# A change to a kernel

A Trainium2 kernel in raw Bass. Each change is traced through the code before it is run; then its result is given, and at the end why.

## The inputs

From the reference program:

~~~python
kernel_name = 'mk_gnn_ffn_d2_gnn_r32_b5c84f'
~~~

The reference program's inputs, by name, type and shape:

~~~text
x: float32 [10000, 512]
src: int32 [5000]
dst: int32 [5000]
edge_type_2: int32 [5000]
edge_weight1: float32 [5000, 1]
L0_gnn_basis1: float32 [30, 512, 512]
L0_gnn_att1: float32 [2, 30]
L0_gnn_gate_w1: float32 [2, 512, 1]
L0_gnn_root1: float32 [512, 512]
L0_gnn_bias1: float32 [512]
L0_gnn_basis2: float32 [30, 512, 512]
L0_gnn_att2: float32 [2, 30]
L0_gnn_gate_w2: float32 [2, 512, 1]
L0_gnn_root2: float32 [512, 512]
L0_gnn_bias2: float32 [512]
L0_ffn_gate_w: float32 [512, 16]
L0_ffn_w1: float32 [16, 512, 64]
L0_ffn_b1: float32 [16, 64]
L0_ffn_w2: float32 [16, 64, 512]
L0_ffn_b2: float32 [16, 512]
L0_ffn_sw1: float32 [512, 64]
L0_ffn_sb1: float32 [64]
L0_ffn_sw2: float32 [64, 512]
L0_ffn_sb2: float32 [512]
L1_gnn_eps: float32 [4]
L1_gnn_We: float32 [4, 1, 512]
L1_gnn_be: float32 [4, 512]
L1_gnn_W1: float32 [4, 512, 512]
L1_gnn_b1: float32 [4, 512]
L1_gnn_gamma: float32 [4, 512]
L1_gnn_beta: float32 [4, 512]
L1_gnn_W2: float32 [4, 512, 512]
L1_gnn_b2: float32 [4, 512]
L1_ffn_w_up: float32 [64, 512]
L1_ffn_w_down: float32 [512, 64]
~~~

## The kernel

This version passes the check below. Parts that the changes do not touch are left out, as marked.

~~~python
import concourse.bass as bass
from concourse import mybir
from concourse.alu_op_type import AluOpType as ALU
from contextlib import ExitStack, contextmanager
F32, F32R, BF16 = mybir.dt.float32, mybir.dt.float32r, mybir.dt.bfloat16
I32, U32 = mybir.dt.int32, mybir.dt.uint32
ACT = mybir.ActivationFunctionType
AX = mybir.AxisListType
P = 128
N, D, E = 10000, 512, 5000
KC = D // P
RELATIONS, BASES = 2, 30
EXPERTS, HID = 16, 64
CAP = 625
LAYERS = 4
GROUP = 256
TILES = GROUP // P
NG = -(-N // GROUP)
REST = N - (NG - 1) * GROUP
ET = -(-E // P)
EP = ET * P
# ... lines 22 to 27 stand in the diff
QT = 4
QGROUPS = LTILES // QT
NO_ROW = float(1 << 20)
def wait(eng, sem, value):
    if not isinstance(value, int) or value > 0:
        eng.wait_ge(sem, value)
def pipeline(eng, stages, count=NG, short_last=True, ways=2):
    deepest = max(lag for lag, _ in stages)
    first = deepest + ways
# ... lines 37 to 51 left out
def static_pipeline(stages, count):
    for r in range(count + max(lag for lag, _ in stages)):
        for lag, step in stages:
            if 0 <= r - lag < count:
                step(r - lag)
# ... lines 57 to 59 left out
        eng.nop(nofuse=True)
# ... lines 61 to 64 left out
def rows(dram, g, last):
    if last:
        return dram[g * GROUP:g * GROUP + REST, :].rearrange("(t p) d -> p t d", t=1)
    return dram[bass.ds(g * GROUP, GROUP), :].rearrange("(t p) d -> p t d", p=P)
def part(tile, last):
    return tile[0:REST, 0:1, :] if last else tile[:, :, :]
class Core:
    BANK, INDEXED = 56, 10
    def __init__(self, nc):
        self.nc = nc
        self.sems = [nc.alloc_semaphore(name=f"phase_sem{i}") for i in range(self.BANK)]
# ... lines 76 to 78 left out
    def span(names, sems):
        first = sems[names[0]].num
# ... lines 81 to 92 left out
            def sbuf(n, shape, dt=F32):
                return memory.enter_context(self.nc.sbuf_tensor(f"{name}_{n}", shape, dt))
# ... lines 95 to 108 left out
def row_stats(eng, s, g, x, bn, mv, last, negated=None):
# ... lines 110 to 121 left out
    eng.tensor_scalar(mv[0:n, 0:k, 1], mv[0:n, 0:k, 1], EPS, None, ALU.add).then_inc(s["var"], 1)
# ... lines 123 to 126 left out
    eng.tensor_tensor(rs[0:n, 0:k], mv[0:n, 0:k, 1], half[0:n, 0:k], ALU.pow).then_inc(s["rstd"], 1)
# ... lines 128 to 136 left out
EDGE_ROWS, LAST = 64 + ET, 64
# ... lines 138 to 153 left out
        self.table = [nc.dram_tensor(f"edge_table{k}", (EP, 4), F32).ap() for k in range(KEYS)]
# ... lines 155 to 163 left out
PARTS = ("hi", "lo")
# ... lines 165 to 174 left out
    W = 4
# ... lines 176 to 185 left out
        hl = sbuf("hl", [P, KEYS, 2, ET])
# ... lines 187 to 201 left out
        shift = sbuf("shift", [ET, EDGE_ROWS])
# ... lines 203 to 212 left out
        bn = [sbuf(f"bn{q}", [P, TILES, 6]) for q in range(W)]
        mv = [sbuf(f"mv{q}", [P, TILES, 2]) for q in range(W)]
        rs, ng, nb = ([sbuf(f"{n}{q}", [P, TILES]) for q in range(W)] for n in ("rs", "ng", "nb"))
        ld, st = [s[f"ld{q}"] for q in range(W)], [s[f"st{q}"] for q in range(2)]
# ... lines 217 to 240 left out
        last = lambda g: g == NG - 1
# ... lines 242 to 263 left out
                    eng.tensor_tensor(nb[q][0:n, 0:k], ng[q][0:n, 0:k], rs[q][0:n, 0:k], ALU.mult).then_inc(s["nb"], 1)
# ... lines 265 to 282 left out
                def load(g):
                    q = g % W
                    if g == W - 1:
                        eng.wait_ge(s["zdone"], 16)
                    wait(eng, s["norm"], g - W + 1)
                    eng.dma_start(part(x[q], last(g)), rows(rows_in, g, last(g))).then_inc(ld[q], 16)
# ... lines 289 to 559 left out
        def sbuf(n, shape, dt=F32):
            return nc.alloc_sbuf_tensor(f"cst_{n}", shape, dt)
        self.half = sbuf("half", [P, KC])
        self.ident = sbuf("ident", [P, P])
# ... lines 564 to 567 left out
        self.before = early_sbuf("before", [P, P])
        self.after = early_sbuf("after", [P, P])
# ... lines 570 to 582 left out
class Split:
    def __init__(self, s, raw, value, hi, lo):
        self.s, self.raw, self.value, self.hi, self.lo = s, raw, value, hi, lo
    def load(self, eng):
        eng.dma_start(self.raw[:, :, :], self.value).then_inc(self.s["w"], 16)
    def high(self, eng):
        eng.wait_ge(self.s["w"], 16)
        eng.activation(self.hi[:, :, :], self.raw[:, :, :], ACT.Copy).then_inc(self.s["whi"], 1)
    def low(self, eng):
        eng.wait_ge(self.s["whi"], 1)
        eng.tensor_tensor(self.lo[:, :, :], self.raw[:, :, :], self.hi[:, :, :].bitcast(F32), ALU.subtract).then_inc(self.s["wlo"], 1)
# ... lines 594 to 596 left out
    eng.matmul(out, a_hi, b_hi, start=start, stop=False)
    eng.matmul(out, a_lo, b_hi, start=False, stop=False)
    return eng.matmul(out, a_hi, b_lo, start=False, stop=stop)
def relation_phase(core, cst, ed, table, gate_w, weights, bias, root):
    nc = core.nc
    W = 4
# ... lines 603 to 622 left out
        split = Split(s, sbuf("root_raw", [P, KC, D]), *root)
# ... lines 624 to 630 left out
        ga, st = [s[f"swg{q}"] for q in range(W)], [s[f"st{q}"] for q in range(W)]
# ... lines 632 to 683 left out
                    eng.tensor_tensor(xl[q][:, :], x[q][:, :], xh[q][:, :].bitcast(F32), ALU.subtract).then_inc(s["lo"], 1)
# ... lines 685 to 702 left out
                def low(t, h, q, last):
                    eng.wait_ge(s["pth"], t + 1)
                    eng.tensor_tensor(ptl[q % 2][:, :, :, :], A[q % 2][:, :, :, :], pth[q % 2][:, :, :, :].bitcast(F32),
                                      ALU.subtract).then_inc(s["ptl"], 1)
# ... lines 707 to 726 left out
                def high(t, h, q, last):
                    eng.wait_ge(s["A"], t + 1)
                    wait(eng, s["B"], t - 1)
                    eng.activation(pth[q % 2][:, :, :, :], A[q % 2][:, :, :, :], ACT.Copy).then_inc(s["pth"], 1)
# ... lines 731 to 754 left out
def root_phase(core, cst, ed, rows_in, root, half, rows_out, skip=None, normed=None, attr=None, fetch=None):
    nc = core.nc
    fin = skip is not None
    R, S = 4, 3
# ... lines 759 to 762 left out
        xin = [sbuf(f"xin{q}", [P, TILES, D]) for q in range(R)]
        agg = [sbuf(f"agg{q}", [P, TILES, D]) for q in range(R)]
# ... lines 765 to 768 left out
        nrm = [sbuf(f"nrm{q}", [P, TILES, D]) for q in range(S)] if fin else None
        bn, mv = [sbuf(f"bn{q}", [P, TILES, 6]) for q in range(S)], [sbuf(f"mv{q}", [P, TILES, 2]) for q in range(S)]
        rs, ng, nb = ([sbuf(f"{n}{q}", [P, TILES]) for q in range(S)] for n in ("rs", "ng", "nb"))
        T = [psum(f"T{q}", [P, KC, GROUP]) for q in range(2)]
        O = [psum(f"O{q}", [P, TILES, D]) for q in range(2)]
        ld, lx = [s[f"ld{q}"] for q in range(R)], [s[f"lx{q}"] for q in range(R)]
# ... lines 775 to 781 left out
        st, sn = [s[f"st{q}"] for q in range(S)], [s[f"sn{q}"] for q in range(S)]
        last = lambda g: g == NG - 1
# ... lines 784 to 787 left out
                def load(g):
                    q = g % R
                    wait(eng, s["T"], g - R + 1)
                    eng.dma_start(part(xin[q], last(g)), rows(rows_in, g, last(g))).then_inc(ld[q], 16)
                    if fetch and g == NG // 2:
                        load_weights(eng, *fetch, s["wld"])
                    if fin:
                        wait(eng, s["y"], g - R + 1)
                        eng.dma_start(part(skp[q], last(g)), rows(skip, g, last(g))).then_inc(lx[q], 16)
# ... lines 797 to 845 left out
                    eng.tensor_tensor(nb[q][0:n, 0:k], ng[q][0:n, 0:k], rs[q][0:n, 0:k], ALU.mult).then_inc(s["nb"], 1)
# ... lines 847 to 849 left out
                def high(g):
                    split_hi(eng, s, g, g % 2, last(g), T, xh)
# ... lines 852 to 874 left out
                def low(g):
                    split_lo(eng, s, g, g % 2, last(g), T, xh, xl)
# ... lines 877 to 897 left out
                        eng.tensor_copy(a_hi[j][:, :], a_in[j][:, :]).then_inc(s["at"], 1)
# ... lines 899 to 918 left out
    eng.tensor_tensor(xl[q][:, :, 0:w], T[q][:, :, 0:w], xh[q][:, :, 0:w].bitcast(F32), ALU.subtract).then_inc(s["lo"], 1)
# ... lines 920 to 923 left out
SL = CAP // TPE
ST = EXPERTS * TPE
BLOCK = 125
NB = N // BLOCK
# ... lines 928 to 932 left out
    M = HID + EXPERTS
    W = 4
# ... lines 935 to 942 left out
        xin, rsd, y = (ring(n, [P, TILES, D], ways=W) for n in ("xin", "rsd", "y"))
# ... lines 944 to 953 left out
        T = [psum(f"T{t}", [P, KC, P]) for t in range(TILES)]
# ... lines 955 to 958 left out
        ld, lr, st = ([s[f"{n}{q}"] for q in range(W)] for n in ("ld", "lr", "st"))
        last = lambda g: g == NG - 1
# ... lines 961 to 979 left out
                def load(g):
                    wait(eng, s["T"], turned(g - W) if g >= W else 0)
                    eng.dma_start(part(xin[g % W], last(g)), rows(rows_in, g, last(g))).then_inc(ld[g % W], 16)
# ... lines 983 to 1041 left out
                def high(g):
                    q = g % 2
                    wait(eng, s["hm"], g - 1)
                    for t, n in tiles(g):
                        eng.wait_ge(s["T"], turned(g - 1) + t + 1 if g else t + 1)
                        eng.activation(xh[q][:, :, t * P:t * P + n], T[t][:, :, 0:n], ACT.Copy).then_inc(s["hi"], 1)
                    if g == 0:
                        eng.wait_ge(s["w"], 80)
                        eng.activation(w1h[:, :, :], w1r[:, :, :], ACT.Copy)
                        eng.activation(w2h[:, :], w2r[:, :], ACT.Copy).then_inc(s["whi"], 1)
# ... lines 1052 to 1082 left out
                def low(g):
                    q = g % 2
                    for t, n in tiles(g):
                        ts = slice(t * P, t * P + n)
                        eng.wait_ge(s["hi"], turned(g - 1) + t + 1 if g else t + 1)
                        eng.tensor_tensor(xl[q][:, :, ts], T[t][:, :, 0:n], xh[q][:, :, ts].bitcast(F32), ALU.subtract).then_inc(s["lo"], 1)
                    if g == 0:
                        eng.wait_ge(s["whi"], 1)
                        eng.tensor_tensor(w1l[:, :, :], w1r[:, :, :], w1h[:, :, :].bitcast(F32), ALU.subtract)
                        eng.tensor_tensor(w2l[:, :], w2r[:, :], w2h[:, :].bitcast(F32), ALU.subtract).then_inc(s["wlo"], 1)
# ... lines 1093 to 1147 left out
        before = sbuf("before", [P, 1])
        last = sbuf("last", [P, LINE // BLOCK])
# ... lines 1150 to 1211 left out
                eng.tensor_tensor_scan(scan[:, :], eq[:, :], eq[:, :], 0.0, ALU.add, ALU.bypass).then_inc(s["sc"], 1)
# ... lines 1213 to 1233 left out
def routed_phase(core, cst, rows_in, w1, b1, w2, b2, table, ends, routed):
    nc = core.nc
    R = 3
    K = HID + 1
    WIDE = 2 * BLOCK + 1
    HALF = SL * TPE // 2 + 2 - SL * TPE // 2 % 2
    names = ("w0 w1 whi wlo tab0 tab ends io base first hot look line cnt tok T hi lo hm act gh gl one O ev swg0 swg1 swg2 sws")
    with core.phase("routed", names) as (s, sbuf, psum):
# ... lines 1242 to 1260 left out
        T = [psum(f"T{j}", [P, KC, P]) for j in range(2)]
# ... lines 1262 to 1268 left out
        with nc.Block() as block:
# ... lines 1270 to 1307 left out
            def _(eng):
# ... lines 1309 to 1316 left out
                def turn_and_down(r):
                    e, f = r - 2, r - 3
                    for i in span:
# ... lines 1320 to 1326 left out
                        if 0 <= f < EXPERTS:
# ... lines 1328 to 1330 left out
                            cols = slice(i * SL, (i + 1) * SL)
                            three(eng, O[n % 2][:, :], gh_f[:, cols], gl_f[:, cols], w2h[q][:, :], w2l[q][:, :], True, True).then_inc(s["O"], 1)
                def up(e):
# ... lines 1334 to 1337 left out
                    for b in range(2):
                        cols = slice(b * HALF, (b + 1) * HALF)
# ... lines 1340 to 1353 left out
            def _(eng):
# ... lines 1355 to 1366 left out
                def high(e):
                    wait(eng, s["hm"], e - 1)
                    for i in span:
                        n = e * TPE + i
                        eng.wait_ge(s["T"], n + 1)
                        eng.activation(xh[e % 2][:, :, i * SL:(i + 1) * SL], T[n % 2][:, :, 0:SL], ACT.Copy).then_inc(s["hi"], 1)
# ... lines 1373 to 1386 left out
            def _(eng):
# ... lines 1388 to 1407 left out
                    eng.tensor_tensor(w1l[q][:, :, :], w1r[q][:, :, :], w1h[q][:, :, :].bitcast(F32), ALU.subtract).then_inc(s["wlo"], 1)
                    eng.wait_ge(s["whi"], e * 2 + 2)
                    eng.tensor_tensor(w2l[q][:, :], w2r[q][:, :], w2h[q][:, :].bitcast(F32), ALU.subtract).then_inc(s["wlo"], 1)
                def low_and_weigh(r):
                    e, f = r - 2, r - 3
                    for i in span:
                        if 0 <= e < EXPERTS:
                            n = e * TPE + i
                            cols = slice(i * SL, (i + 1) * SL)
# ... lines 1417 to 1423 left out
                            eng.tensor_scalar(res[i][f % 2][:, :], O[n % 2][:, :], score[:, n:n + 1], None, ALU.mult).then_inc(s["ev"], 1)
# ... lines 1425 to 1444 left out
def layer_of(a, layer):
    v = a[bass.ds(layer, 1)]
    names = " ".join("abc"[:len(a.shape) - 1])
    return v.rearrange(f"one {names} -> (one {names.split()[0]}) {' '.join(names.split()[1:])}")
def message_phase(core, ed, table, layer, weight, ident, half, normal):
    nc = core.nc
# ... lines 1451 to 1463 stand in the diff
        x = [sbuf(f"x{q}", [P, D]) for q in range(R)]
        z = [sbuf(f"z{q}", [P, D]) for q in range(2)]
# ... lines 1466 to 1469 left out
        bn, mv = sbuf("bn", [P, ET, 6]), sbuf("mv", [P, ET, 2])
        rs, nb = sbuf("rs", [P, ET]), sbuf("nb", [P, ET])
# ... lines 1472 to 1474 left out
        ga, st = [s[f"swg{q}"] for q in range(R)], [s[f"st{q}"] for q in range(W)]
# ... lines 1476 to 1481 left out
        with nc.Block() as block:
            @block.sync
            def _(eng):
                eng.dma_start(attr_terms.ap().bitcast(F32), layer_of(ed.attr_rows, layer)).then_inc(s["terms"], 16)
# ... lines 1486 to 1490 left out
                split.load(eng)
                eng.wait_ge(s["zero"], 1)
                def store(t):
                    eng.wait_ge(s["res"], t + 1)
# ... lines 1495 to 1502 stand in the diff
                def gather(t):
                    if t >= R:
                        wait_sum(eng, t - R)
                    eng.indirect_dma_start(x[t % R][:, :], None, table,
                                           bass.IndirectOffsetOnAxis(ap=ed.partner[1][:, t:t + 1], axis=0)).then_inc(ga[t % R], 16)
                def rstd(t):
                    eng.wait_ge(s["var"], t + 1)
                    eng.tensor_tensor(rs[:, t:t + 1], mv[:, t, 1:2], half[:, 0:1], ALU.pow).then_inc(s["rstd"], 1)
                static_pipeline([(0, gather)] + ([(3, rstd)] if normal else []), ET)
            @block.vector
            def _(eng):
                def stats(t):
                    eng.wait_ge(ga[t % R], (t // R + 1) * 16)
                    eng.bn_stats(bn[:, t, :], x[t % R][:, :]).then_inc(s["bn"], 1)
                    eng.wait_ge(s["bn"], t + 1)
                    eng.bn_aggr(mv[:, t, :], bn[:, t, :]).then_inc(s["aggr"], 1)
                    eng.wait_ge(s["aggr"], t + 1)
                    eng.tensor_scalar(mv[:, t, 1:2], mv[:, t, 1:2], EPS, None, ALU.add).then_inc(s["var"], 1)
                def shift(t):
                    eng.wait_ge(s["rstd"], t + 1)
                    eng.scalar_tensor_tensor(nb[:, t:t + 1], mv[:, t, 0:1], -1.0, rs[:, t:t + 1], ALU.mult, ALU.mult).then_inc(s["nb"], 1)
# ... lines 1524 to 1531 left out
                def low(t):
                    eng.wait_ge(s["mh"], t + 1)
                    wait(eng, s["B"], t - W + 1)
# ... lines 1535 to 1545 stand in the diff
            def _(eng):
                def norm(t):
                    eng.wait_ge(s["nb"], t + 1)
                    eng.activation(x[t % R][:, :], x[t % R][:, :], ACT.Identity, bias=nb[:, t:t + 1], scale=rs[:, t:t + 1]).then_inc(s["nx"], 1)
                def high(t):
                    wait_sum(eng, t)
                    wait(eng, s["B"], t - W + 1)
                    eng.activation(mh[t % W][:, :], sum_of(t)[:, :], ACT.Relu).then_inc(s["mh"], 1)
                def result(t):
# ... lines 1555 to 1565 stand in the diff
                    if t == XR:
                        eng.wait_ge(s["more"], 16)
# ... lines 1568 to 1576 left out
                    if normal:
                        eng.wait_ge(s["nx"], t + 1)
                    else:
                        eng.wait_ge(ga[t % R], (t // R + 1) * 16)
                    eng.matmul(X[t % XR][:, :], ident[:, :], x[t % R][:, :], start=False, stop=True).then_inc(s["X"], 1)
# ... lines 1582 to 1590 left out
                static_pipeline([(0, attr), (2, sums)], ET)
                for q in range(W):
                    eng.wait_ge(st[q], 32 * (ET // W))
# ... lines 1594 to 1607 stand in the diff
        xh = [sbuf(f"xh{q}", [P, KC, GROUP], F32R) for q in range(2)]
        xl = [sbuf(f"xl{q}", [P, KC, GROUP], F32R) for q in range(2)]
        T = [psum(f"T{q}", [P, KC, GROUP]) for q in range(2)]
        O = [psum(f"O{q}", [P, KC, GROUP]) for q in range(2)]
        ld, ga = (s["ld0"], s["ld1"]), [s[f"swg{i}"] for i in range(R)]
        last = lambda g: g == NG - 1
        at = lambda g: slice(g * GROUP, g * GROUP + width_of(last(g)))
        mixed = lambda g: min((g + 1) * TILES, len(tiles))
        with nc.Block() as block:
            @block.sync
            def _(eng):
# ... lines 1619 to 1628 stand in the diff
                    g, t, n = tiles[j]
                    c = g * TILES + t
                    wait(eng, s["mix"], j - R + 1)
                    eng.indirect_dma_start(agg[j % R][0:n, :], None, ed.sums[1],
                                           bass.IndirectOffsetOnAxis(ap=ed.where[1][0:n, c:c + 1], axis=0)).then_inc(ga[j % R], 16)
                def rstd(g):
                    wait(eng, s["nx"], g - W + 1)
# ... lines 1636 to 1646 left out
            def _(eng):
# ... lines 1648 to 1654 left out
                def product(g):
                    w_, q = width_of(last(g)), g % 2
# ... lines 1657 to 1666 left out
            def _(eng):
# ... lines 1668 to 1672 left out
                def norm(g):
                    eng.wait_ge(s["nb"], g + 1)
                    for t, n in tiles_of(last(g)):
                        m = eng.activation(xin[g % 2][0:n, t, :], xin[g % 2][0:n, t, :], ACT.Identity,
                                           bias=nb[g % W][0:n, t:t + 1], scale=rs[g % W][0:n, t:t + 1])
                    m.then_inc(s["nx"], 1)
                def high(g):
                    split_hi(eng, s, g, g % 2, last(g), T, xh)
                eng.wait_ge(s["b1"], 16)
                if normal:
                    static_pipeline([(1, high), (0, norm), (2, evacuate)], NG)
                else:
                    static_pipeline([(0, high), (1, evacuate)], NG)
            @block.vector
            def _(eng):
                eng.wait_ge(s["eps"], 16)
# ... lines 1689 to 1695 stand in the diff
                    n, k = (REST, 1) if last(g) else (P, TILES)
                    wait(eng, s["nx"], g - W + 1)
                    eng.wait_ge(s["rstd"], g + 1)
                    eng.scalar_tensor_tensor(nb[g % W][0:n, 0:k], mv[g % W][0:n, 0:k, 0], -1.0, rs[g % W][0:n, 0:k],
                                             ALU.mult, ALU.mult).then_inc(s["nb"], 1)
                def mix(g):
# ... lines 1702 to 1708 stand in the diff
                        eng.scalar_tensor_tensor(xin[g % 2][0:n, t, :], xin[g % 2][0:n, t, :], e_t[0:n, :], agg[j % R][0:n, :],
# ... lines 1710 to 1718 stand in the diff
                if normal:
                    static_pipeline([(4, statistics(0, KC - 1)), (1, shift), (2, low), (4, statistics(KC - 1, KC)), (1, mix), (0, row_statistics)], NG)
                else:
# ... lines 1722 to 1730 stand in the diff
        mv = sbuf("mv", [P, KC, 2])
        rs = sbuf("rs", [P, KC])
        scl = sbuf("scl", [P, KC])
        ms = sbuf("ms", [P, KC])
# ... lines 1735 to 1750 stand in the diff
                eng.dma_start(b2t[:, :], b2[bass.ds(layer, 1), :].rearrange("one d -> (one d)").partition_broadcast(P)).then_inc(s["b2"], 16)
                def store(g, h, q, last):
                    wait_apart(eng, s["y"], g + 1)
                    eng.dma_start(rows(table, g, last), part(y[q], last)).then_inc(st[q], 16)
                pipeline(eng, [(0, store)])
                for q in range(2):
                    eng.wait_ge(st[q], 16 * (NG // 2))
            @block.gpsimd
            def _(eng):
                eng.wait_ge(s["var"], 1)
                eng.tensor_tensor(rs[:, :], mv[:, :, 1], cst.half[:, :], ALU.pow).then_inc(s["rstd"], 1)
            @block.vector
            def _(eng):
                for o in range(KC):
                    m = eng.bn_aggr(mv[:, o, :], stats[:, o, :, :].rearrange("a g k -> a (g k)"))
# ... lines 1766 to 1771 stand in the diff
                eng.wait_ge(s["sc"], 1)
                eng.tensor_tensor(ms[:, :], mv[:, :, 0], scl[:, :], ALU.mult).then_inc(s["mean"], 1)
                eng.wait_ge(s["mean"], 1)
                eng.tensor_tensor(shf[:, :], bt[:, :], ms[:, :], ALU.subtract).then_inc(s["aff"], 1)
# ... lines 1776 to 1782 stand in the diff
                    eng.wait_ge(s["M"], g + 1)
# ... lines 1784 to 1833 stand in the diff
        group = lambda dram, g: dram[g * LGROUP:(g + 1) * LGROUP, :].rearrange("(t p) d -> p t d", p=LT)
        def skip_at(g, t):
            if g == 0:
                return y[0:LT, 1, t, :].rearrange("p (a c) -> p a c", a=2)
            return hT[0:LT, 2 * t:2 * t + 2, (g - 1) * GROUP:g * GROUP]
# ... lines 1839 to 1854 stand in the diff
            @block.gpsimd
            def _(eng):
                eng.wait_ge(s["var"], 1)
                eng.tensor_tensor(rs[:, :], mv[:, :, 1], cst.half[:, :], ALU.pow).then_inc(s["rstd"], 1)
            @block.vector
            def _(eng):
                for o in range(KC):
                    m = eng.bn_aggr(mv[:, o, :], stats[:, o, :, :].rearrange("a g k -> a (g k)"))
# ... lines 1863 to 1868 stand in the diff
                eng.wait_ge(s["sc"], 1)
                eng.tensor_tensor(ms[:, :], mv[:, :, 0], scl[:, :], ALU.mult).then_inc(s["mean"], 1)
                eng.wait_ge(s["mean"], 1)
# ... lines 1872 to 1878 stand in the diff
                    eng.wait_ge(s["M"], g + 1)
                    wait(eng, s["y"], (g - 1) * TILES)
                    if g == 1:
                        eng.wait_ge(s["bn"], TILES)
                        eng.wait_ge(s["st"], BOTH * TILES)
                    for t in range(TILES):
                        eng.tensor_tensor(y[0:LT, q, t, :], O[g % 4][0:LT, t, :], b2t[0:LT, :], ALU.add).then_inc(s["add"], 1)
                def add_skip(g):
# ... lines 1887 to 1891 left out
                        eng.scalar_tensor_tensor(skip_at(g, t), own, 0.0, skip_at(g, t), ALU.max, ALU.add).then_inc(s["y"], 1)
# ... lines 1893 to 1914 stand in the diff
            @block.tensor
# ... lines 1916 to 1929 stand in the diff
    LVL = 127.0
    R, S = 6, 3
    names = ("ld0 ld1 ld2 ld3 ld4 ld5 st0 st1 st2 sm sq va vr rstd nb magic nrm amax unit lvl k0 rnd rnd3 T qT U h0 h1 h2 am2 u2 lv2 "
             "k1 s1 s2 T2 q2T O y wld wabs wsum wmean wclip wrec wrnd wq wT wcp")
    with core.phase("quant", names) as (s, sbuf, psum):
# ... lines 1935 to 1942 left out
        sm, df, dev, sq, va, vr, rs, nb, half = (sbuf(n, [LT, LTILES]) for n in ("sm", "df", "dev", "sq", "va", "vr", "rs", "nb", "half"))
# ... lines 1944 to 1949 left out
        T = [psum(f"T{q}", [P, QT, P]) for q in range(2)]
# ... lines 1951 to 1956 left out
        ld, st = [s[f"ld{q}"] for q in range(R)], [s[f"st{q}"] for q in range(S)]
# ... lines 1958 to 1962 left out
        with nc.Block() as block:
            @block.sync
            def _(eng):
                def load(g):
                    wait(eng, s["y"], (g - R + 1) * QT)
                    two_parts(eng, x[g % R][:, :, :], group(rows_in, g), ld[g % R])
# ... lines 1969 to 1984 left out
                    eng.tensor_tensor(rs[:, part_], vr[:, part_], half[:, part_], ALU.pow).then_inc(s["rstd"], 1)
            @block.vector
            def _(eng):
# ... lines 1988 to 2071 left out
                def shift(g):
# ... lines 2073 to 2076 left out
                        eng.scalar_tensor_tensor(nb[:, parts[g]], sm[:, parts[g]], -0.5, rs[:, parts[g]], ALU.mult, ALU.mult).then_inc(s["nb"], 1)
# ... lines 2078 to 2085 left out
            def _(eng):
                def norm(g):
# ... lines 2088 to 2157 left out
def scratch(nc, name, shape):
    return nc.dram_tensor(name, shape, F32).ap()
def first_gnn(core, cst, ed, a, x, normed, hidden, rows_out, normed_out, combined, weights):
    nc = core.nc
    for n, table in ((1, normed), (2, hidden)):
        with nc.sbuf_tensor(f"root_hi{n}", [P, KC, D], F32R) as hi, nc.sbuf_tensor(f"root_lo{n}", [P, KC, D], F32R) as lo:
# ... lines 2164 to 2169 left out
def first_ffn(core, cst, a, x, normed, probs, rows_out):
    nc = core.nc
    table, ends = scratch(nc, "slot_table", (EXPERTS * NB, 2 * BLOCK)), scratch(nc, "slot_ends", (EXPERTS * NB,))
# ... lines 2173 to 2176 left out
def second_gnn(core, cst, ed, a, g, skip, rows_out, stats, rowst):
    nc = core.nc
    def one_layer(layer, first, final):
        table = skip if first else g
# ... lines 2181 to 2195 stand in the diff
    one_layer(LAYERS - 1, False, True)
def second_ffn(core, cst, a, x, rowst, out):
    quantized_phase(core, cst, x, rowst, a["L1_ffn_w_up"], a["L1_ffn_w_down"], out)
def build(nc, a, out):
    core = Core(nc)
    ed = Edges(nc)
# ... lines 2202 to 2204 left out
    with ExitStack() as early:
        cst = Constants(core, early)
# ... lines 2207 to 2209 left out
        with nc.sbuf_tensor("room", [P, len(PARTS) * RELATIONS * KC, D], F32) as room:
            pass
        with nc.sbuf_tensor("relation_weights", [P, len(PARTS) * RELATIONS * KC, D], F32R) as weights:
            front_phase(core, ed, cst, a["src"], a["dst"], a["edge_type_2"], a["edge_weight1"], a["x"], normed0, networks, combined,
                        room, weights)
# ... lines 2215 to 2221 stand in the diff
_INS = """x src dst edge_type_2 edge_weight1 L0_gnn_basis1 L0_gnn_att1 L0_gnn_gate_w1 L0_gnn_root1 L0_gnn_bias1
    L0_gnn_basis2 L0_gnn_att2 L0_gnn_gate_w2 L0_gnn_root2 L0_gnn_bias2 L0_ffn_gate_w L0_ffn_w1 L0_ffn_b1 L0_ffn_w2
    L0_ffn_b2 L0_ffn_sw1 L0_ffn_sb1 L0_ffn_sw2 L0_ffn_sb2 L1_gnn_eps L1_gnn_We L1_gnn_be L1_gnn_W1 L1_gnn_b1
    L1_gnn_gamma L1_gnn_beta L1_gnn_W2 L1_gnn_b2 L1_ffn_w_up L1_ffn_w_down""".split()
# ... lines 2226 to 2246 left out
~~~

## The check

Each version is built for the chip and then run in the instruction-level simulator with its race detector on. The run must end, and the outputs must be finite and agree with the reference within bounds. A version can fail by a data race, a semaphore race, a deadlock, NaN or inf, wrong values, a read of memory that it has not written, or a refusal by the build. The simulator fills memory that was never written with NaN and refuses most reads of bytes that still belong to an earlier tile.

## Change 1, to the kernel above

~~~diff
--- before.py
+++ after.py
@@ -22,6 +22,7 @@
 EPS = 1e-5
 MAGIC = 1.5 * 2.0 ** 23
 LT, LT_MOST, BOTH = 125, 120, 32
+PAIRS = -(-NG // 2)
 LGROUP = TILES * LT
 LGROUPS = N // LGROUP
 LTILES = N // LT
@@ -1451,13 +1452,15 @@
     W, R, XR = 4, 8, 4
     CHUNK = 5
     HEAD = XR * P
+    SPLIT_AT = ET // 2
     summed = lambda t: normal or t % 2 == 0
     of_pe = lambda t: sum(summed(k) for k in range(t + 1))
     of_dve = lambda t: max(0, t + 1) - of_pe(t)
     names = ("w whi wlo terms more sel0 sel1 sel2 sel3 sel4 sel5 sel6 sel7 E X z mh ml B res zero H hres done st0 st1 st2 st3 "
-             "bn aggr var rstd nb nx swg0 swg1 swg2 swg3 swg4 swg5 swg6 swg7")
+             "bn aggr var rstd nb nx xin swg0 swg1 swg2 swg3 swg4 swg5 swg6 swg7")
     with core.phase("message", names) as (s, sbuf, psum):
-        split = Split(s, sbuf("weight_raw", [P, KC, D]), *weight)
+        split = Split(s, *weight)
+        raw = weight[0]
         edge_terms, attr_terms = sbuf("edge_terms", [TERMS, EP], F32R), sbuf("attr_terms", [TERMS, D], F32R)
         select = sbuf("select", [P, ET, P], F32R)
         borders = sbuf("borders", [EDGE_ROWS, D])
@@ -1495,8 +1498,12 @@
                     eng.dma_start(ed.sums[1][t * P:(t + 1) * P, :], res[t % W][:, :]).then_inc(st[t % W], 16)
                     eng.dma_start(borders[t:LAST + t + 1:LAST, :], res[t % W][0:P:P - 1, :]).then_inc(st[t % W], 16)
                 static_pipeline([(0, store)], ET)
+                eng.wait_ge(s["wlo"], 1)
+                for g in range(2):
+                    eng.dma_start(raw[:, g * TILES:(g + 1) * TILES, :], rows(table, g, False)).then_inc(s["xin"], 16)
                 eng.wait_ge(s["hres"], 1)
                 eng.dma_start(ed.sums[1][EP:EP + ET, :], hres[:, :]).then_inc(s["done"], 16)
+                eng.wait_ge(s["xin"], 32)
                 eng.wait_ge(s["done"], 16)
             @block.gpsimd
             def _(eng):
@@ -1535,11 +1542,13 @@
                     eng.scalar_tensor_tensor(ml[t % W][:, :], sum_of(t)[:, :], 0.0, mh[t % W][:, :].bitcast(F32),
                                              ALU.max, ALU.subtract).then_inc(s["ml"], 1)
                 eng.memset(borders[:, :], 0.0).then_inc(s["zero"], 1)
+                def weight_low(t):
+                    if t == SPLIT_AT + W:
+                        split.low(eng)
                 if normal:
-                    static_pipeline([(0, stats), (1, shift), (3, low)], ET)
+                    static_pipeline([(0, stats), (1, shift), (3, low), (3, weight_low)], ET)
                 else:
-                    static_pipeline([(0, add), (1, low)], ET)
-                split.low(eng)
+                    static_pipeline([(0, add), (1, low), (1, weight_low)], ET)
                 eng.wait_ge(s["H"], 1)
                 eng.tensor_copy(hres[:, :], H[:, :]).then_inc(s["hres"], 1)
             @block.scalar
@@ -1555,11 +1564,13 @@
                     eng.wait_ge(s["B"], t + 1)
                     wait(eng, st[t % W], t // W * 32)
                     eng.activation(res[t % W][:, :], B[t % 2][:, :], ACT.Copy).then_inc(s["res"], 1)
+                def weight_high(t):
+                    if t == SPLIT_AT:
+                        split.high(eng)
                 if normal:
-                    static_pipeline([(0, norm), (1, high), (3, result)], ET)
+                    static_pipeline([(0, norm), (1, high), (3, result), (3, weight_high)], ET)
                 else:
-                    static_pipeline([(0, high), (2, result)], ET)
-                split.high(eng)
+                    static_pipeline([(0, high), (2, result), (2, weight_high)], ET)
             @block.tensor
             def _(eng):
                 def attr(t):
@@ -1594,14 +1605,14 @@
                 eng.matmul(H[:, :], ed.merge[1][:, :], borders[:, :], start=True, stop=True).then_inc(s["H"], 1)
 def hidden_phase(core, cst, ed, table, eps, b1, w, layer, hT, stats, normal):
     nc = core.nc
-    wh, wl = w
+    raw, next_weight, wh, wl = w
     R, W = 3, 2
     tiles = [(g, t, n) for g in range(NG) for t, n in tiles_of(g == NG - 1)]
-    names = "eps eps1 b1 ld0 ld1 mix T hi lo M ev bn stats aggr var rstd nb nx swg0 swg1 swg2"
+    names = "eps eps1 b1 ld0 ld1 mix T hi lo M ev bn stats aggr var rstd nb nx w2 swg0 swg1 swg2"
     with core.phase("hidden", names) as (s, sbuf, psum):
         e_t = sbuf("eps", [P, 1])
         b1t = sbuf("b1", [P, KC])
-        xin = [sbuf(f"xin{q}", [P, TILES, D]) for q in range(2)]
+        xin = [raw[:, q * TILES:(q + 1) * TILES, :] for q in range(2)]
         rbn, mv = ([sbuf(f"{n}{q}", [P, TILES, k]) for q in range(W)] for n, k in (("rbn", 6), ("mv", 2)))
         rs, nb = ([sbuf(f"{n}{q}", [P, TILES]) for q in range(W)] for n in ("rs", "nb"))
         agg = [sbuf(f"agg{i}", [P, D]) for i in range(R)]
@@ -1619,10 +1630,12 @@
                 eng.dma_start(e_t[:, :], eps[bass.ds(layer, 1)].partition_broadcast(P)).then_inc(s["eps"], 16)
                 eng.dma_start(b1t[:, :], b1[bass.ds(layer, 1), :].rearrange("one (c p) -> (one p) c", p=P),
                               allow_slow_non_contiguous=True).then_inc(s["b1"], 16)
-                def load(g):
-                    wait(eng, s["T"], g - 1)
+                for g in range(2, NG):
+                    eng.wait_ge(s["T"], g - 1)
                     eng.dma_start(part(xin[g % 2], last(g)), rows(table, g, last(g))).then_inc(ld[g % 2], 16)
-                static_pipeline([(0, load)], NG)
+                eng.wait_ge(s["T"], NG)
+                eng.dma_start(raw[:, :, :], next_weight).then_inc(s["w2"], 16)
+                eng.wait_ge(s["w2"], 16)
             @block.gpsimd
             def _(eng):
                 def gather(j):
@@ -1689,7 +1702,7 @@
                 eng.tensor_scalar(e_t[:, :], e_t[:, :], 1.0, None, ALU.add).then_inc(s["eps1"], 1)
                 eng.wait_ge(s["eps1"], 1)
                 def row_statistics(g):
-                    eng.wait_ge(ld[g % 2], (g // 2 + 1) * 16)
+                    wait(eng, ld[g % 2], g // 2 * 16)
                     wait(eng, s["nb"], g - W + 1)
                     row_stats(eng, s, g, xin[g % 2], rbn[g % W], mv[g % W], last(g))
                 def shift(g):
@@ -1702,7 +1715,7 @@
                     if normal:
                         eng.wait_ge(s["nx"], g + 1)
                     else:
-                        eng.wait_ge(ld[g % 2], (g // 2 + 1) * 16)
+                        wait(eng, ld[g % 2], g // 2 * 16)
                     for t, n in tiles_of(last(g)):
                         j = g * TILES + t
                         eng.wait_ge(ga[j % R], (j // R + 1) * 16)
@@ -1710,9 +1723,11 @@
                                                  ALU.mult, ALU.add).then_inc(s["mix"], 1)
                 def statistics(first, end):
                     def step(g):
+                        if g % 2 == 0 and not last(g):
+                            return
                         eng.wait_ge(s["ev"], g + 1)
                         for o in range(first, end):
-                            eng.bn_stats(stats[:, o, g, :], hT[:, o, at(g)]).then_inc(s["bn"], 1)
+                            eng.bn_stats(stats[:, o, g // 2, :], hT[:, o, g // 2 * 2 * GROUP:at(g).stop]).then_inc(s["bn"], 1)
                     return step
                 def low(g):
                     split_lo(eng, s, g, g % 2, last(g), T, xh, xl)
@@ -1722,9 +1737,9 @@
                     static_pipeline([(0, mix), (1, low), (2, statistics(0, KC))], NG)
 def output_phase(core, cst, table, gamma, beta, b2, weight, layer, hT, stats):
     nc = core.nc
-    names = "w whi wlo ld b2 agg var rstd sc mean aff nrm hi lo M add y st0 st1"
+    names = "whi wlo n0 h0 l0 ld b2 agg var rstd sc mean aff nrm hi lo M add y st0 st1"
     with core.phase("output", names) as (s, sbuf, psum):
-        _, wh, wl = weight
+        raw, wh, wl = weight
         gm = sbuf("gm", [P, KC])
         bt = sbuf("bt", [P, KC])
         b2t = sbuf("b2t", [P, D])
@@ -1735,16 +1750,13 @@
         shf = sbuf("shf", [P, KC])
         hh = [sbuf(f"hh{q}", [P, KC, GROUP], F32R) for q in range(2)]
         hl = [sbuf(f"hl{q}", [P, KC, GROUP], F32R) for q in range(2)]
-        y_both = sbuf("y", [P, 2, TILES, D])
-        y = [y_both[:, q] for q in range(2)]
-        split = Split(s, y_both.ap().rearrange("a q t d -> a (q t) d"), *weight)
+        y = [raw[:, q * TILES:(q + 1) * TILES, :] for q in range(2)]
         O = [psum(f"O{q}", [P, TILES, D]) for q in range(2)]
         st = (s["st0"], s["st1"])
         at = lambda g, w_: slice(g * GROUP, g * GROUP + w_) if isinstance(g, int) else bass.ds(g * GROUP, w_)
         with nc.Block() as block:
             @block.sync
             def _(eng):
-                split.load(eng)
                 for t, a in ((gm, gamma), (bt, beta)):
                     eng.dma_start(t[:, :], a[bass.ds(layer, 1), :].rearrange("one (c p) -> (one p) c", p=P),
                                   allow_slow_non_contiguous=True).then_inc(s["ld"], 16)
@@ -1766,6 +1778,11 @@
                 m.then_inc(s["agg"], 1)
                 eng.wait_ge(s["agg"], 1)
                 eng.tensor_scalar(mv[:, :, 1], mv[:, :, 1], EPS, None, ALU.add).then_inc(s["var"], 1)
+                def weight_low(c):
+                    eng.wait_ge(s["whi"], c + 1)
+                    eng.tensor_tensor(wl[:, c, :], raw[:, c, :], wh[:, c, :].bitcast(F32), ALU.subtract).then_inc(s["wlo"], 1)
+                for c in range(KC // 2):
+                    weight_low(c)
                 eng.wait_ge(s["rstd"], 1)
                 eng.wait_ge(s["ld"], 32)
                 eng.tensor_tensor(scl[:, :], rs[:, :], gm[:, :], ALU.mult).then_inc(s["sc"], 1)
@@ -1776,7 +1793,12 @@
                 eng.wait_ge(s["b2"], 16)
                 def low(g, h, q, last):
                     w_ = width_of(last)
-                    eng.wait_ge(s["hi"], g + 1)
+                    if isinstance(g, int) and g == 0:
+                        for o in range(KC):
+                            eng.wait_ge(s["h0"], o + 1)
+                            eng.tensor_tensor(hl[q][:, o, 0:w_], hT[:, o, 0:w_], hh[q][:, o, 0:w_].bitcast(F32), ALU.subtract).then_inc(s["l0"], 1)
+                        return
+                    eng.wait_ge(s["hi"], g)
                     eng.tensor_tensor(hl[q][:, :, 0:w_], hT[:, :, at(g, w_)], hh[q][:, :, 0:w_].bitcast(F32), ALU.subtract).then_inc(s["lo"], 1)
                 def add(g, h, q, last):
                     n, k = (REST, 1) if last else (P, TILES)
@@ -1784,50 +1806,63 @@
                     wait(eng, st[q], h * 16)
                     eng.tensor_tensor(part(y[q], last), part(O[q], last), b2t[0:n, :].unsqueeze(1).to_broadcast([n, k, D]),
                                       ALU.add).then_inc(s["add"], 1)
-                split.low(eng)
+                for c in range(KC // 2, KC):
+                    weight_low(c)
                 pipeline(eng, [(0, low), (1, add)])
             @block.scalar
             def _(eng):
                 def normal(g, h, q, last):
                     w_ = width_of(last)
+                    if isinstance(g, int) and g == 0:
+                        for o in range(KC + 1):
+                            if o < KC:
+                                eng.activation(hT[:, o, 0:w_], hT[:, o, 0:w_], ACT.Relu, bias=shf[:, o:o + 1], scale=scl[:, o:o + 1]).then_inc(s["n0"], 1)
+                            if o > 0:
+                                eng.wait_ge(s["n0"], o)
+                                eng.activation(hh[q][:, o - 1, 0:w_], hT[:, o - 1, 0:w_], ACT.Copy).then_inc(s["h0"], 1)
+                        return
                     for o in range(KC):
                         m = eng.activation(hT[:, o, at(g, w_)], hT[:, o, at(g, w_)], ACT.Relu, bias=shf[:, o:o + 1], scale=scl[:, o:o + 1])
                     m.then_inc(s["nrm"], 1)
-                    eng.wait_ge(s["nrm"], g + 1)
+                    eng.wait_ge(s["nrm"], g)
                     wait_apart(eng, s["M"], g - 1)
                     eng.activation(hh[q][:, :, 0:w_], hT[:, :, at(g, w_)], ACT.Copy).then_inc(s["hi"], 1)
                 def finish(g, h, q, last):
                     eng.wait_ge(s["add"], g + 1)
                     eng.activation(part(y[q], last), part(y[q], last), ACT.Relu).then_inc(s["y"], 1)
-                split.high(eng)
+                for c in range(KC):
+                    eng.activation(wh[:, c, :], raw[:, c, :], ACT.Copy).then_inc(s["whi"], 1)
                 eng.wait_ge(s["aff"], 1)
                 pipeline(eng, [(0, normal), (2, finish)])
             @block.tensor
             def _(eng):
                 def product(g, h, q, last):
-                    eng.wait_ge(s["lo"], g + 1)
+                    starts = isinstance(g, int) and g == 0
+                    if not starts:
+                        eng.wait_ge(s["lo"], g)
                     wait(eng, s["add"], g - 1)
                     for t, n in tiles_of(last):
                         ts = slice(t * P, t * P + n)
                         for c in range(KC):
+                            if starts and t == 0:
+                                eng.wait_ge(s["l0"], c + 1)
+                                eng.wait_ge(s["wlo"], c + 1)
                             m = three(eng, O[q][0:n, t, :], hh[q][:, c, ts], hl[q][:, c, ts], wh[:, c, :], wl[:, c, :], c == 0, c == KC - 1)
                     m.then_inc(s["M"], 1)
-                eng.wait_ge(s["wlo"], 1)
                 pipeline(eng, [(0, product)])
 def two_parts(eng, out, in_, sem):
     eng.dma_start(out[0:LT_MOST], in_[0:LT_MOST]).then_inc(sem, 16)
     eng.dma_start(out[LT_MOST:LT], in_[LT_MOST:LT]).then_inc(sem, 16)
 def last_output_phase(core, cst, table, skip, gamma, beta, b2, weight, layer, hT, stats, rowst):
     nc = core.nc
-    names = "w whi wlo ld b2 agg var rstd sc mean aff nrm hi lo M add y bn st sk0 sk1 sk2 sk3"
+    names = "whi wlo n0 h0 l0 ld b2 agg var rstd sc mean aff nrm hi lo M add y bn st sk0 sk1 sk2 sk3"
     with core.phase("output", names) as (s, sbuf, psum):
-        _, wh, wl = weight
+        raw, wh, wl = weight
         gm, bt, rs, scl, ms, shf = (sbuf(n, [P, KC]) for n in ("gm", "bt", "rs", "scl", "ms", "shf"))
         b2t = sbuf("b2t", [P, D])
         mv = sbuf("mv", [P, KC, 2])
         hh, hl = ([sbuf(f"{n}{q}", [P, KC, LGROUP], F32R) for q in range(2)] for n in ("hh", "hl"))
-        y = sbuf("y", [P, 2, TILES, D])
-        split = Split(s, y.ap().rearrange("a q t d -> a (q t) d"), *weight)
+        y = raw.ap().rearrange("a (q t) d -> a q t d", q=2)
         O = [psum(f"O{q}", [P, TILES, D]) for q in range(4)]
         sk = [s[f"sk{q}"] for q in range(4)]
         cols = lambda g: slice(g * LGROUP, (g + 1) * LGROUP)
@@ -1839,16 +1874,15 @@
         with nc.Block() as block:
             @block.sync
             def _(eng):
-                split.load(eng)
                 for t, a in ((gm, gamma), (bt, beta)):
                     eng.dma_start(t[:, :], a[bass.ds(layer, 1), :].rearrange("one (c p) -> (one p) c", p=P),
                                   allow_slow_non_contiguous=True).then_inc(s["ld"], 16)
                 eng.dma_start(b2t[:, :], b2[bass.ds(layer, 1), :].rearrange("one d -> (one d)").partition_broadcast(P)).then_inc(s["b2"], 16)
                 def load_skip(g):
                     if g == 0:
-                        eng.wait_ge(s["wlo"], 1)
+                        eng.wait_ge(s["wlo"], KC)
                     else:
-                        eng.wait_ge(s["lo"], g + 1)
+                        eng.wait_ge(s["lo"], g)
                     for t in range(TILES):
                         two_parts(eng, skip_at(g, t), group(skip, g)[:, t, :].rearrange("p (a c) -> p a c", a=2), sk[g % 4])
                 static_pipeline([(0, load_skip)], LGROUPS)
@@ -1863,6 +1897,11 @@
                 m.then_inc(s["agg"], 1)
                 eng.wait_ge(s["agg"], 1)
                 eng.tensor_scalar(mv[:, :, 1], mv[:, :, 1], EPS, None, ALU.add).then_inc(s["var"], 1)
+                def weight_low(c):
+                    eng.wait_ge(s["whi"], c + 1)
+                    eng.tensor_tensor(wl[:, c, :], raw[:, c, :], wh[:, c, :].bitcast(F32), ALU.subtract).then_inc(s["wlo"], 1)
+                for c in range(KC // 2):
+                    weight_low(c)
                 eng.wait_ge(s["rstd"], 1)
                 eng.wait_ge(s["ld"], 32)
                 eng.tensor_tensor(scl[:, :], rs[:, :], gm[:, :], ALU.mult).then_inc(s["sc"], 1)
@@ -1872,7 +1911,12 @@
                 eng.tensor_tensor(shf[:, :], bt[:, :], ms[:, :], ALU.subtract).then_inc(s["aff"], 1)
                 eng.wait_ge(s["b2"], 16)
                 def low(g):
-                    eng.wait_ge(s["hi"], g + 1)
+                    if g == 0:
+                        for o in range(KC):
+                            eng.wait_ge(s["h0"], o + 1)
+                            eng.tensor_tensor(hl[0][:, o, :], hT[:, o, cols(g)], hh[0][:, o, :].bitcast(F32), ALU.subtract).then_inc(s["l0"], 1)
+                        return
+                    eng.wait_ge(s["hi"], g)
                     eng.tensor_tensor(hl[g % 2][:, :, :], hT[:, :, cols(g)], hh[g % 2][:, :, :].bitcast(F32), ALU.subtract).then_inc(s["lo"], 1)
                 def add(g):
                     q = g % 2
@@ -1893,22 +1937,32 @@
                     for t in range(TILES):
                         eng.wait_ge(s["y"], g * TILES + t + 1)
                         eng.bn_stats(rowst[0:LT, g * TILES + t, :], skip_at(g, t)).then_inc(s["bn"], 1)
-                split.low(eng)
+                for c in range(KC // 2, KC):
+                    weight_low(c)
                 static_pipeline([(2, add), (0, low), (2, add_skip)], LGROUPS)
             @block.scalar
             def _(eng):
                 def normal(g):
+                    if g == 0:
+                        for o in range(KC + 1):
+                            if o < KC:
+                                eng.activation(hT[:, o, cols(g)], hT[:, o, cols(g)], ACT.Relu, bias=shf[:, o:o + 1], scale=scl[:, o:o + 1]).then_inc(s["n0"], 1)
+                            if o > 0:
+                                eng.wait_ge(s["n0"], o)
+                                eng.activation(hh[0][:, o - 1, :], hT[:, o - 1, cols(g)], ACT.Copy).then_inc(s["h0"], 1)
+                        return
                     for o in range(KC):
                         m = eng.activation(hT[:, o, cols(g)], hT[:, o, cols(g)], ACT.Relu, bias=shf[:, o:o + 1], scale=scl[:, o:o + 1])
                     m.then_inc(s["nrm"], 1)
-                    eng.wait_ge(s["nrm"], g + 1)
+                    eng.wait_ge(s["nrm"], g)
                     wait(eng, s["M"], g - 1)
                     eng.activation(hh[g % 2][:, :, :], hT[:, :, cols(g)], ACT.Copy).then_inc(s["hi"], 1)
                 def store(g):
                     for t in range(TILES):
                         eng.wait_ge(s["y"], g * TILES + t + 1)
                         two_parts(eng, group(table, g)[:, t, :].rearrange("p (a c) -> p a c", a=2), skip_at(g, t), s["st"])
-                split.high(eng)
+                for c in range(KC):
+                    eng.activation(wh[:, c, :], raw[:, c, :], ACT.Copy).then_inc(s["whi"], 1)
                 eng.wait_ge(s["aff"], 1)
                 static_pipeline([(0, normal), (3, store)], LGROUPS)
                 eng.wait_ge(s["st"], BOTH * TILES * LGROUPS)
@@ -1916,14 +1970,16 @@
             def _(eng):
                 def product(g):
                     q = g % 2
-                    eng.wait_ge(s["lo"], g + 1)
+                    wait(eng, s["lo"], g)
                     wait(eng, s["add"], (g - 3) * TILES)
                     for t in range(TILES):
                         ts = slice(t * LT, (t + 1) * LT)
                         for c in range(KC):
+                            if g == 0 and t == 0:
+                                eng.wait_ge(s["l0"], c + 1)
+                                eng.wait_ge(s["wlo"], c + 1)
                             m = three(eng, O[g % 4][0:LT, t, :], hh[q][:, c, ts], hl[q][:, c, ts], wh[:, c, :], wl[:, c, :], c == 0, c == KC - 1)
                     m.then_inc(s["M"], 1)
-                eng.wait_ge(s["wlo"], 1)
                 static_pipeline([(0, product)], LGROUPS)
 def quantized_phase(core, cst, rows_in, rowst, w_up, w_down, out):
     nc = core.nc
@@ -2181,15 +2237,16 @@
         name = "first" if first else "final" if final else "inner"
         def weight(name):
             return a[name][bass.ds(layer, 1)].rearrange("one (c p) n -> (one p) c n", p=P)
-        with nc.sbuf_tensor(f"layer_hi_{name}", [P, KC, D], F32R) as hi, nc.sbuf_tensor(f"layer_lo_{name}", [P, KC, D], F32R) as lo:
-            message_phase(core, ed, table, layer, (weight("L1_gnn_W1"), hi, lo), cst.ident, cst.half, first)
+        with nc.sbuf_tensor(f"layer_hi_{name}", [P, KC, D], F32R) as hi, nc.sbuf_tensor(f"layer_lo_{name}", [P, KC, D], F32R) as lo, \
+                nc.sbuf_tensor(f"layer_raw_{name}", [P, KC, D], F32) as raw:
+            message_phase(core, ed, table, layer, (raw, weight("L1_gnn_W1"), hi, lo), cst.ident, cst.half, first)
             with nc.sbuf_tensor(f"hT_{name}", [P, KC, N], F32) as hT:
-                hidden_phase(core, cst, ed, table, a["L1_gnn_eps"], a["L1_gnn_b1"], (hi, lo), layer, hT, stats, first)
+                hidden_phase(core, cst, ed, table, a["L1_gnn_eps"], a["L1_gnn_b1"], (raw, weight("L1_gnn_W2"), hi, lo), layer, hT, stats, first)
                 affine = a["L1_gnn_gamma"], a["L1_gnn_beta"], a["L1_gnn_b2"]
                 if final:
-                    last_output_phase(core, cst, rows_out, skip, *affine, (weight("L1_gnn_W2"), hi, lo), layer, hT, stats, rowst)
+                    last_output_phase(core, cst, rows_out, skip, *affine, (raw, hi, lo), layer, hT, stats, rowst)
                 else:
-                    output_phase(core, cst, g, *affine, (weight("L1_gnn_W2"), hi, lo), layer, hT, stats)
+                    output_phase(core, cst, g, *affine, (raw, hi, lo), layer, hT, stats)
     one_layer(0, True, False)
     with nc.Fori(1, LAYERS - 1) as layer:
         one_layer(layer, False, False)
@@ -2215,7 +2272,7 @@
             first_gnn(core, cst, ed, a, a["x"], normed0, hidden, x1, normed1, combined, weights)
         first_ffn(core, cst, a, x1, normed1, probs, x2)
     x3 = scratch(nc, "x3", (N, D))
-    with nc.sbuf_tensor("h_stats", [P, KC, NG, 6], F32) as stats:
+    with nc.sbuf_tensor("h_stats", [P, KC, PAIRS, 6], F32) as stats:
         rowst = stats.ap().rearrange("a c g k -> a (c g) k")[:, 0:LTILES, :]
         second_gnn(core, cst, ed, a, g, x2, x3, stats, rowst)
         second_ffn(core, cst, a, x3, rowst, out)
~~~

### Trace

1. Hunks in order.
- `PAIRS = -(-NG // 2)`: constant.
- `message_phase`: `raw` comes from outside through `Split(s, *weight)`, new semaphore `xin`. Sync loads two row groups into `raw` after `wlo`. `split.low` moves to t = `SPLIT_AT + W` on VectorE, `split.high` to t = `SPLIT_AT` on ScalarE.
- `hidden_phase`: `xin` becomes halves of `raw`, loads start at g = 2, the next weight goes into `raw` (`w2`), `ld` thresholds drop, and `statistics` works on pairs.
- `output_phase` and `last_output_phase`: no weight load, `y` is `raw`, per-chunk `whi`/`wlo`, group 0 runs on `n0`/`h0`/`l0`, and `nrm`/`hi`/`lo` thresholds drop by one.
- `second_gnn`: allocates `layer_raw`. `build`: `h_stats` becomes [P, KC, PAIRS, 6].

2. Constants: NG = ceil(10000/256) = 40, REST = 16, ET = 40, LGROUPS = 40, LTILES = 80, PAIRS = 20, SPLIT_AT = 20.

3. Space. `raw` is 4·512·4 = 8192 B per partition. It replaces `weight_raw` in message (8192), two `xin` in hidden (2·4096) and `y` in output (2·2·512·4 = 8192). `h_stats` shrinks by 1920 B. No growth.

4. Does the split inside the message pipelines deadlock? Normal case: VectorE reaches `weight_low(24)` in round 27, after `low(24)`. That `low` waits for `mh` 25, made by ScalarE `high(24)` in round 25, while `weight_high(20)` stands in ScalarE round 23. Hence `whi` is already on its way. Otherwise `low(24)` is in VectorE round 25, needing `high(24)` in ScalarE round 24, after `weight_high(20)` in round 22. Closed both times by `eng.wait_ge(s["mh"], t + 1)`. The semaphore `w` cannot stall either: `result(4)` needs `st[0]` from store(0), which follows `split.load(eng)` on sync, so any unseen wait before the load has been passed by then.

5. Are the row loads in message ordered after the weight reads of `raw`? `low` reads `raw` after `whi`, which follows the ScalarE read. Sync holds on `eng.wait_ge(s["wlo"], 1)`, so both readers have finished. The two DMAs write disjoint halves and share `xin`, and the only wait is for 32, the full sum. The Trainium skill's DMA page warns that an intermediate value of a shared semaphore proves nothing; no intermediate value is used here. `table` is only read in this phase. Source `rows(table, g, False)` is [P, 2, 512], matching each half.

6. Hidden, first trips. Groups 0 and 1 lie in `raw`, complete before sync leaves the message block. `wait(eng, ld[g % 2], g // 2 * 16)` gives 0 for g = 0, 1; 16 for g = 2, the first load on `ld[0]`; 16 for g = 3. Middle g = 20: 160, loads 2..20 on `ld[0]` number 10. Last g = 39: 304, loads 3..39 on `ld[1]` number 19. All agree. Each load waits T ≥ g-1, as the old `wait(eng, s["T"], g - 1)` did for g ≥ 2.

7. May the weight load overwrite rows still in use? It waits `eng.wait_ge(s["T"], NG)`. Under the load counts one increment marks one transposed group, so 40 marks the last group. Transposes consume `mix` results, after the statistics and `norm` readers of `xin`. `w2` ≥ 16 is waited for on sync before the phase ends. W1's `wh`/`wl` are not touched there.

8. Statistics. Step g = 1 reads hT columns 0:512 after `ev` ≥ 2; g = 21 reads 5120:5632 after `ev` ≥ 22; g = 39 reads 9728:10000 (272 columns) into slot 19 after `ev` ≥ 40. `ev` ≥ g+1 covers the earlier group of the pair too, since all increments are counted. Is a 512-wide `bn_stats` allowed? The message phase already runs `eng.bn_stats(bn[:, t, :], x[t % R][:, :])` on D = 512 columns. Slots 0..19 for every o are written, so `bn_aggr` reads no unwritten slot. The chunks have unequal counts, 512 and 272. They were 256 and 16 before, and that version passes, so the aggregate weighs by count.

9. `rowst`: KC·PAIRS = 80 rows, and `[:, 0:LTILES]` takes 80. It fits exactly. Its writes come after the aggregation that bumped `agg`.

10. Output, weights. ScalarE converts four chunks without a wait; `raw` was finished in hidden. VectorE makes chunks 0 and 1 before `rstd`, 2 and 3 before the pipeline, each on `whi` ≥ c+1. PE waits `wlo` ≥ c+1 in group 0. ScalarE then waits `aff`, which VectorE reaches after chunks that need only `whi` 2. No cycle.

11. Output, group 0. ScalarE: Relu(0) n0 = 1; Relu(1) n0 = 2; wait n0 ≥ 1, copy 0, h0 = 1; and so on; o = 4 copies chunk 3 after n0 ≥ 4. The same-engine read after write has its semaphore. VectorE takes `hl` chunk o at h0 ≥ o+1. PE at t = 0 takes chunk c at l0 ≥ c+1; t = 1 starts when all four have been waited for. Is a loop variable ever 0 without being an int? The pipeline body is partly left out, but `first = deepest + ways` and the negative int thresholds in `wait(eng, s["add"], g - 1)` show an unrolled opening.

12. Shifted counts. g = 1: `nrm` ≥ 1 is group 1's own increment; `hi` ≥ 1 and `lo` ≥ 1 likewise. g = 20: 20 increments from groups 1..20. g = 39: 39. Buffer reuse of `hh` at g = 2 still waits M ≥ 1, and M counts group 0. `hl` follows through `hi`. No stall: `low(1)` needs `normal(1)`, whose M threshold is 0.

13. `y` over `raw`. `add(0)` waits M ≥ 1; PE's group 0 waited `wlo` ≥ 4, hence all reads of `raw` are over. The next layer's `split.load` comes after sync's `st` waits of 320 on each half, so no store is still reading.

14. Last output: skip loads. `load_skip(0)` writes `raw` half 1 after `wlo` ≥ 4, so the reads have ended. For g ≥ 1 the target is hT columns (g-1)·256 to g·256, and `lo` ≥ g now means `low(g)` is done. Columns through (g+1)·250 are finished: g = 1: 256 ≤ 500; g = 20: 5120 ≤ 5250; g = 39: 9984 ≤ 10000. Does `lo` ≥ 1 cover `low(0)`, which no longer bumps `lo`? It sits earlier on VectorE, and the Trainium skill's PSUM page calls that queue strict FIFO, while its VectorE page says the next operation does not start until the pipe empties. The reads of group 0 are therefore over. PE reads `hh`/`hl`, not hT.

15. Last output: the rest. `wait(eng, s["lo"], g)` skips at g = 0, where l0 and `wlo` stand in. `add(1)` into half 1 still waits for `bn` and `st` ≥ 64 = 32·2. Views match: `raw` as "a (q t) d" with q = 2 gives [P, 2, 2, 512].

16. Semaphores and operands. Message names 35 against `BANK` 56, and 8 `swg` names against `INDEXED` 10; the lists of the other changed phases are shorter, and `w` is no longer used in the output phases. All two-input VectorE operands added start at partition 0. PSUM use is unchanged, one bank per `O[q][:, t]`.

17. Forecast: no fault was found. The riskiest new access is the skip DMA into hT after the lowered `lo` threshold, closed by `eng.wait_ge(s["lo"], g)` with group g's own increment behind it on the VectorE queue. What remains is the unseen part of `pipeline` and `row_stats`.

Verdict before the run: it passes the check (chance of passing: 88 in 100).

### Result

The version passed the check. It also gave the right result on a Trainium2 chip.

## Why change 1 passed

A near version deadlocked:

~~~text
DeadlockException: Deadlock detected!
simulate(): machine quiescent with 16 timeline(s) still parked — deadlock:
  Core 0: DVE waits for SP, SP waits for ACT, ACT waits for DVE.
  The program has branches, so an instruction said to be still to come may never run.
  Core 0: DVE is stuck at I-19663 (TensorTensor, kernel.py:594): phase_sem1 (Sem101) is 0 and must be >= 1. SP I-37546 (DMACopy, kernel.py:1854) would add 16, but comes 651 instructions after I-19110, where SP is stuck; 25 more instructions would add to it.
  Core 0: SP is stuck at 
~~~

From that version to this one:

~~~diff
--- before.py
+++ after.py
@@ -1544,5 +1544,5 @@
                 eng.memset(borders[:, :], 0.0).then_inc(s["zero"], 1)
                 def weight_low(t):
-                    if t == SPLIT_AT:
+                    if t == SPLIT_AT + W:
                         split.low(eng)
                 if normal:
~~~

The split now runs inside the message pipelines, so VectorE stops at `eng.wait_ge(s["whi"], 1)` while ScalarE may still need VectorE to reach `split.high`. In the normal layer ScalarE meets `weight_high` for t = 20 in round 23, behind `norm(23)`, which waits for `nb` 24. VectorE makes that in `shift(23)`, in round 24.

With `if t == SPLIT_AT + W:` the VectorE wait falls in round 27, behind that shift. `low(24)` just before it needs `mh` 25 from ScalarE's round 25, so `split.high` is already issued. In the other layers the wait is in round 25 and `weight_high` in round 22.

With `if t == SPLIT_AT:` the wait falls in round 23, one round before the shift: DVE waits for `whi`, ACT for `nb`, and SP for a later `res`. The message shows this ring: "SP waits for ACT, ACT waits for DVE", with DVE at a TensorTensor on `phase_sem1` equal to 0. It does not print ACT's instruction; `norm(23)` is the likely one, from the code. The later SP increment it names is likely a later phase reusing that semaphore.

The deciding rule comes from the code's round order: a wait must come after everything its producer's queue needs first.

The trace in hindsight. The forecast was right. Step 4 decided it: `mh` 25 places VectorE's wait behind `weight_high(20)`, with rounds 27, 25 and 23 correct, and 25, 24 and 22 in the other case.

Step 14 is false in "the next operation does not start until the pipe empties": the VectorE page adds that a next op that is not held starts earlier. The strict FIFO remains.

Step 7 rested on left-out transpose lines and step 11 on the left-out body of `pipeline`; the pass settles in the simulator that both hold there. It also settles the aggregation of chunks of 512 and 272 columns in step 8.

To carry over. When a one-time step that waits on another engine is moved into static pipelines, write out the round of each side and check that the waiting engine has already issued everything the other needs to reach its producer. Here one round too early deadlocks.
